# A change to a kernel

A Trainium2 kernel in raw Bass. Each change is traced through the code before it is run; then its result is given, and at the end why.

## The inputs

From the reference program:

~~~python
kernel_name = 'mk_seq_preln_d2_jaxref_r8_2044e9'
~~~

The reference program's inputs, by name, type and shape:

~~~text
L0_attn_hidden_states: float32 [8, 256, 128]
L0_attn_W_qkv: float32 [2048, 128]
L0_attn_conv_w: float32 [2048, 1, 4]
L0_attn_W_z: float32 [1024, 128]
L0_attn_W_b: float32 [16, 128]
L0_attn_W_a: float32 [16, 128]
L0_attn_dt_bias: float32 [16]
L0_attn_A_log: float32 [16]
L0_attn_norm_weight: float32 [64]
L0_attn_W_out: float32 [128, 1024]
L0_ffn_gate_w: float32 [8, 128]
L0_ffn_gate_b: float32 [8]
L0_ffn_w1: float32 [8, 128, 176]
L0_ffn_b1: float32 [8, 176]
L0_ffn_w3: float32 [8, 128, 176]
L0_ffn_b3: float32 [8, 176]
L0_ffn_w2: float32 [8, 176, 128]
L0_ffn_b2: float32 [8, 128]
L0_ffn_sw1: float32 [128, 176]
L0_ffn_sb1: float32 [176]
L0_ffn_sw3: float32 [128, 176]
L0_ffn_sb3: float32 [176]
L0_ffn_sw2: float32 [176, 128]
L0_ffn_sb2: float32 [128]
L1_attn_ln1_g: float32 [128]
L1_attn_ln1_b: float32 [128]
L1_attn_ln2_g: float32 [128]
L1_attn_ln2_b: float32 [128]
L1_attn_Wqkv: float32 [128, 384]
L1_attn_Wo: float32 [128, 128]
L1_attn_W1: float32 [128, 512]
L1_attn_b1: float32 [512]
L1_attn_W2: float32 [512, 128]
L1_attn_b2: float32 [128]
L1_ffn_shared_up: float32 [1, 128, 512]
L1_ffn_shared_down: float32 [1, 512, 128]
L1_ffn_routed_up: float32 [8, 128, 512]
L1_ffn_routed_down: float32 [8, 512, 128]
L1_ffn_router_w: float32 [128, 8]
~~~

## The kernel

This version passes the check below. Parts that the changes do not touch are left out, as marked.

~~~python
from contextlib import ExitStack
import numpy as np
import concourse.bass as bass
from concourse import mybir
F32 = mybir.dt.float32
BF16 = mybir.dt.bfloat16
ALU = mybir.AluOpType
ACT = mybir.ActivationFunctionType
X_AXIS = mybir.AxisListType.X
XY_AXIS = mybir.AxisListType.XY
P = 128
SEQS, SEQ = 8, 256
CH = SEQ // P
PAIRS, G = SEQS // 2, 2 * CH
KH, VH, DH = 8, 16, 64
QK_TILES, V_TILES = 4, 8
MIX = 2 * QK_TILES + V_TILES
NP = MIX // 2
TAPS = 4
BATCH = 4
NB = VH // BATCH
BLOCK = 32
QUADS = P // BLOCK
HEADS = CH * VH
# ... lines 25 to 27 left out
UP0 = 14
AH, AD, AP = 16, 8, 32
# ... lines 30 to 37 stand in the diff
C_END = C_RESET + G * E
ATANH = [1.0 / k for k in (15, 13, 11, 9, 7, 5, 3)]
# ... lines 40 to 58 left out
POOL_STEPS2 = 1
def constants():
# ... lines 61 to 68 stand in the diff
    sin[:, 0::2] *= -1
    for j in range(CH):
        for q, scale in enumerate((AD ** -0.5, 1.0)):
# ... lines 72 to 78 left out
class Steps:
    def __init__(self, engine, sem, seq, per_seq):
        self.engine, self.sem, self.seq, self.per_seq, self.n = engine, sem, seq, per_seq, 0
    def did(self, instruction):
        self.n += 1
        instruction.then_inc(self.sem, 1)
    def settle(self, but=0):
        if self.n > but:
            self.engine.wait_ge(self.sem, self.seq * self.per_seq + self.n - but)
def program(nc, t, out):
    with ExitStack() as ctx:
        def sb(name, shape, dt=F32):
            return ctx.enter_context(nc.sbuf_tensor(name, shape, dt))
# ... lines 92 to 98 stand in the diff
        half_power = sb("half_power", [P, VH * CH])
        w_ba = sb("w_ba", [P, 2 * VH])
        conv_w = sb("conv_w", [P, MIX, TAPS])
        dt_bias = sb("dt_bias", [P, VH])
        a_log = sb("a_log", [P, VH])
        exp_a = sb("exp_a", [P, 2, VH])
# ... lines 105 to 140 left out
        inv = carve(1, [BLOCK, BLOCK])
        inv_tmp = carve(1, [256])
        tt = carve(1, [HEADS, 2 * BLOCK])
        xs32 = carve(1, [HEADS, BLOCK])
        xs64 = carve(1, [HEADS, DH])
        assert taken[1] == AT_MIX
        uc = atc
# ... lines 148 to 158 left out
        w_z = carve(1, [VH * DH])
# ... lines 160 to 162 left out
        hz = carve(1, [CH, VH, DH])
# ... lines 164 to 182 stand in the diff
        v_tok = carve(1, [CH, VH, DH])
        eps = carve(1, [VH, DH])
        w_eps = carve(1, [VH, DH])
        state = carve(1, [QK_TILES, P])
# ... lines 187 to 192 stand in the diff
        logit = sb("logit", [P, G, E])
# ... lines 194 to 223 left out
        pool_pad = sb("pool_pad", [P, 3])
# ... lines 225 to 228 left out
        ps = ctx.enter_context(nc.psum_tensor("ps", [P, 8, 512], F32))
        names = (
            "consts_in small_in w_a_in w_b_in w_c_in w_d_in m_down_in w2r_cleared setup_pool setup_dve setup_act "
# ... lines 232 to 240 stand in the diff
            "pair_loaded ln_var ln_rstd norm_scaled h_ready hT_psum hT_ready "
# ... lines 242 to 249 left out
        def after(engine, name, count):
            if count > 0:
                engine.wait_ge(s[name], count)
        def stages(it):
            return 0 <= it < SEQS, 0 <= it + 1 < SEQS, 0 <= it + 2 < SEQS
        def over_heads(ap, n):
            return ap.unsqueeze(1).to_broadcast([ap.shape[0], n, ap.shape[1]])
        def over_last(ap, n):
            return ap.unsqueeze(2).to_broadcast([ap.shape[0], ap.shape[1], n])
# ... lines 259 to 312 left out
        def _(pool):
# ... lines 314 to 322 left out
            pool.dma_start(w2r[DH:DH + H1R, 1:E:2, :], t["w2r"][DH:DH + H1R, 0:E // 2, :]).then_inc(s["w_b_in"], 16)
# ... lines 324 to 326 left out
            pool.memset(pool_pad[:, 1:2], 0.0).then_inc(s["x_stored"], 1)
# ... lines 328 to 335 stand in the diff
            pool.wait_ge(s["small_in"], 16 * 6)
            pool.tensor_scalar(w_out[:, :, :], w_out[:, :, :], norm_w[:, 0:1], None, ALU.mult)\
                .then_inc(s["norm_scaled"], 1)
            pool.wait_ge(s["consts_in"], 16)
            def inverse_root_of_norm(f):
# ... lines 341 to 357 stand in the diff
                pool.tensor_tensor(o_rstd[:, :], ssq[:, :], half_power[:, 0:VH], ALU.pow).then_inc(s["o_rstd_ready"], 1)
            for it in range(-2, SEQS):
                has_i, has_n, has_f = stages(it)
# ... lines 361 to 378 stand in the diff
                pool.tensor_tensor(rstd[:, lo:hi], var_eps[:, lo:hi], half_power[:, lo:hi], ALU.pow)\
                    .then_inc(s["ln_rstd"], 1)
            def pair_layers(it, more):
# ... lines 382 to 391 left out
                pool.tensor_tensor(x2[:, :, :], x2[:, :, :], h_tok[:, :, :], ALU.add).then_inc(s["h_pool"], 1)
# ... lines 393 to 403 left out
        def _(act):
# ... lines 405 to 417 left out
            act.activation(exp_a[:, :, :], exp_a[:, :, :], ACT.Exp).then_inc(s["setup_act"], 1)
            act.wait_ge(s["setup_pool"], 3)
            def turned_norm(f):
                act.wait_ge(s["d_hT_psum"], f + 1)
                after(act, "z_psum", 4 * (f - 2))
                act.activation(hT3[:, f % 3, :], ps[:, 3, 0:SEQ], ACT.Copy).then_inc(s["d_hT_ready"], 1)
            def exponentials(f):
# ... lines 425 to 434 stand in the diff
                    after(act, "qs_psum", 2 * (f - 1))
                if p == QK_TILES:
                    after(act, "vtok_psum", 4 * f)
                for j in range(2):
                    m = 2 * p + j
                    act.activation(conv_tile(f, m), ps[:, PAIR_BANK[p], j * SEQ:(j + 1) * SEQ], ACT.Copy,
                                   scale=conv_w[:, m, TAPS - 1:TAPS]).then_inc(s["seeded"], 1)
            def silu(f, p):
                act.wait_ge(s["conv_done"], NP * f + p + 1)
# ... lines 444 to 447 left out
                act.activation(both, both, ACT.Silu).then_inc(s["qk_silu" if p < QK_TILES else "v_silu"], 1)
            def v_tokens(n, c, j):
                act.wait_ge(s["vtok_psum"], 4 * n + 2 * c + j + 1)
                after(act, "e_psum", 4 * n)
                act.activation(v_tok[:, c, 8 * j:8 * (j + 1), :], ps[:, 3 + j, :].rearrange("p (a b) -> p a b", b=DH),
                               ACT.Copy).then_inc(s["vtok_ready"], 1)
            def k_tokens(n):
                act.wait_ge(s["ktok_psum"], n + 1)
                after(act, "s_psum", n)
                act.activation(k_tok[:, :, :], ps[:, 3, :].rearrange("p (a b) -> p a b", b=P), ACT.Copy)\
                    .then_inc(s["ktok_ready"], 1)
            def diagonal_blocks(n, c):
                hs = slice(VH * c, VH * (c + 1))
                act.wait_ge(s["at_ready"], CH * NB * n + NB * (c + 1))
                after(act, "b32_psum", 2 * n)
                after(act, "um_blocks", QUADS * n)
                for q in range(QUADS):
                    r = slice(BLOCK * q, BLOCK * (q + 1))
                    act.activation(atc[r, hs, :], at[r, hs, r], ACT.Copy).then_inc(s["atc_ready"], 1)
# ... lines 467 to 472 stand in the diff
                act.wait_ge(s["tt_ready"], n + 1)
                act.activation(tt[BLOCK:2 * BLOCK, :, BLOCK:2 * BLOCK], tt[BLOCK:2 * BLOCK, :, 0:BLOCK], ACT.Copy)\
                    .then_inc(s["t2_ready"], 1)
            def unit_blocks(n, q):
# ... lines 477 to 483 stand in the diff
                after(act, "e_psum", 4 * n)
# ... lines 485 to 492 stand in the diff
                after(act, "b64_psum", 4 * n)
                act.activation(xs64[64:128, hs, :], ps[64:128, LEVEL64[2 * c + g], :].rearrange("p (h d) -> p h d", d=DH), ACT.Copy)\
                    .then_inc(s["x64_ready"], 1)
            def merged64(n, c, g):
                hs = slice(VH * c + 8 * g, VH * c + 8 * (g + 1))
# ... lines 498 to 500 left out
            def solutions(i, c):
                if c == 0:
                    after(act, "o_psum", 4 * i)
                else:
                    act.wait_ge(s["o_psum"], 4 * i + 2)
                    act.wait_ge(s["we_ready"], NB * (i + 1))
# ... lines 507 to 510 left out
            def gate(i, c, j):
# ... lines 512 to 518 stand in the diff
                after(act, "qs_psum", 2 * i)
                act.activation(state[:, :, :], ps[:, 6, :].rearrange("p (a b) -> p a b", b=P), ACT.Copy)\
                    .then_inc(s["s_ready"], 1)
            def squares(i, c):
                act.wait_ge(s["hz_ready"], 4 * i + 2 * (c + 1))
                after(act, "o_var", CH * i + c)
                act.activation(hsq[:, :, :], hz[:, c, :, :], ACT.Square).then_inc(s["hz_sq"], 1)
            def turned_heads(i, c, j):
# ... lines 527 to 531 left out
                act.activation(hzT[:, 4 * j:4 * (j + 1), :], ps[:, (6 if c == 0 else 5 + j), :].rearrange("p (a b) -> p a b", b=P),
                               ACT.Copy).then_inc(s["hzT_ready"], 1)
# ... lines 534 to 561 stand in the diff
                            v_tokens(n, c, j)
# ... lines 563 to 594 left out
                if has_f:
                    silu(f, 0)
                    silu(f, 1)
# ... lines 598 to 609 stand in the diff
            def turned_first(i):
                act.wait_ge(s["hT_psum"], i * N_HT + 1)
                act.activation(hT0, ps[:, 7, :], ACT.Copy).then_inc(s["hT_ready"], 1)
            def pair_layers(it, more):
                def transpose_out(k, gb=None):
                    act.wait_ge(s["hT_psum"], it * N_HT + k + 1)
                    src = ps[:, 7, :]
                    if gb is None:
                        act.activation(hT, src, ACT.Copy).then_inc(s["hT_ready"], 1)
                    else:
                        act.activation(hT, src, ACT.Identity, bias=ln_gb[:, 2 * gb + 1:2 * gb + 2],
                                       scale=ln_gb[:, 2 * gb:2 * gb + 1]).then_inc(s["hT_ready"], 1)
# ... lines 622 to 630 left out
                for k, i in enumerate(UP_ORDER):
                    act.wait_ge(s["up_psum"], it * UP0 + k + 1)
                    act.activation(gate3[k % 4], ps[:, 2 * (k % 3) + 1, :], ACT.Identity,
                                   bias=b3[:, i:i + 1]).then_inc(s["gate_done"], 1)
# ... lines 635 to 688 left out
        def _(pe):
            pe.wait_ge(s["consts_in"], 16)
            pe.wait_ge(s["setup_pool"], 3)
            pe.wait_ge(s["setup_dve"], 2)
            pe.wait_ge(s["w_a_in"], 64)
            pe.wait_ge(s["norm_scaled"], 1)
# ... lines 695 to 733 stand in the diff
                    pe.wait_ge(s["conv_done"], NP * f + p - 1)
# ... lines 735 to 741 stand in the diff
                    pe.wait_ge(s["vtok_ready"], 4 * (n + 1))
                else:
                    pe.wait_ge(s["ktok_ready"], n + 1)
                for j in range(2):
                    m = 2 * p + j
# ... lines 747 to 771 stand in the diff
                    m, r = khead(2 * b + g)
                    mm = pe.matmul(ps[:, 2, 2 * P * g:2 * P * (g + 1)].rearrange("p (q n) -> p q n", q=2),
# ... lines 774 to 788 stand in the diff
                    mm = pe.transpose(ps[:, 3 + j, m * P:(m + 1) * P], mix_v[:, 4 * j + m, c * P:(c + 1) * P], ident)
                mm.then_inc(s["vtok_psum"], 1)
            def k_tokens(n):
                pe.wait_ge(s["vtok_ready"], 4 * n + 3)
                for m in range(QK_TILES):
                    mm = pe.transpose(ps[:, 3, m * P:(m + 1) * P], mix_qk[n % 2][:, QK_TILES + m, 0:P], ident)
                mm.then_inc(s["ktok_psum"], 1)
            def solve32(i, n, c, has_i):
                if c == 0:
                    pe.wait_ge(s["tt_ready"], n + 1)
# ... lines 799 to 912 left out
            for it in range(-2, SEQS):
                has_i, has_n, has_f = stages(it)
                i, n, f = it, it + 1, it + 2
                if has_n:
                    key_products(n, 0)
# ... lines 918 to 969 stand in the diff
                    turn_heads(i, n, 0, 1, has_n)
                if has_f:
# ... lines 972 to 993 left out
                if has_f:
# ... lines 995 to 1007 stand in the diff
                    mm = pe.transpose(ps[:, 7, c * P:(c + 1) * P], h_tok[:, c, :], ident)
# ... lines 1009 to 1211 left out
        def _(dve):
# ... lines 1213 to 1233 left out
            def norm_after(me, src, dst, chunks, prefix, count):
                dve.wait_ge(s[prefix + "ln_rstd"], count)
                for c in range(*chunks):
                    ins = dve.tensor_scalar(dst[:, c, :], src[:, c, :], mv[:, c, 0:1], rstd[:, c:c + 1],
# ... lines 1238 to 1248 left out
            def convolve(me, f, p):
                dve.wait_ge(s["seeded"], f * MIX + 2 * p + 2)
                for sh in range(1, TAPS):
                    if sh > 1:
                        me.settle()
                    for j in range(2):
                        m = 2 * p + j
                        ins = dve.scalar_tensor_tensor(
# ... lines 1257 to 1260 left out
                ins.then_inc(s["conv_done"], 1)
            def exponents(me, i):
# ... lines 1263 to 1284 stand in the diff
                    me.did(dve.tensor_tensor(sp_z[:, :, :], sp_s[:, :, :], sp_s[:, :, :], ALU.mult))
                    me.settle()
                    me.did(dve.tensor_scalar(sp_p[:, :, :], sp_z[:, :, :], ATANH[0], None, ALU.mult))
                    for a in ATANH[1:]:
                        me.settle()
                        me.did(dve.scalar_tensor_tensor(sp_p[:, :, :], sp_p[:, :, :], a, sp_z[:, :, :], ALU.add, ALU.mult))
                if part == 2:
                    me.settle()
                    me.did(dve.scalar_tensor_tensor(sp_p[:, :, :], sp_p[:, :, :], 1.0, sp_s[:, :, :], ALU.add, ALU.mult))
                    me.did(dve.tensor_scalar(pre[:, :, :], pre[:, :, :], 0.0, None, ALU.max))
# ... lines 1295 to 1343 stand in the diff
                    me.did(dve.transpose(inv, atc[:, :, :].rearrange("p b i -> p i b")))
                for j in range(max(first, 1), last):
                    rows = BLOCK - 1 - j
                    tmp = inv_tmp[:, 0:rows * j].rearrange("p (i c) -> p i c", c=j)
                    me.settle()
# ... lines 1349 to 1362 stand in the diff
                hs = slice(8 * g, 8 * (g + 1))
                if g == 0:
                    dve.wait_ge(s["z_done"], 4 * i + 2 * (c + 1))
                dve.wait_ge(s["o_psum"], 4 * i + 2 * c + g + 1)
                o = halves((7, 5)[g])
                if c == 1:
# ... lines 1369 to 1375 stand in the diff
                me.did(dve.tensor_reduce(ssq[:, :], hsq[:, :, :], X_AXIS, ALU.add))
                me.settle()
                dve.tensor_scalar(ssq[:, :], ssq[:, :], 1.0 / DH, 1e-6, ALU.mult, ALU.add).then_inc(s["o_var"], 1)
# ... lines 1379 to 1389 left out
            def take_state(me, i):
# ... lines 1391 to 1405 stand in the diff
                has_i, has_n, has_f = stages(it)
                i, n, f = it, it + 1, it + 2
# ... lines 1408 to 1451 stand in the diff
                    normalise(i, 0)
# ... lines 1453 to 1701 left out
~~~

## The check

Each version is built for the chip and then run in the instruction-level simulator with its race detector on. The run must end, and the outputs must be finite and agree with the reference within bounds. A version can fail by a data race, a semaphore race, a deadlock, NaN or inf, wrong values, a read of memory that it has not written, or a refusal by the build. The simulator fills memory that was never written with NaN and refuses most reads of bytes that still belong to an earlier tile. The race detector takes semaphore waits and drains, with what follows from them, as order. Queue order serves between TensorE's matmuls and transposes, except in the row-tile case below; on another engine it does not order a compute instruction's write after an earlier compute instruction's read, whatever the distance. It also counts as data races, when nothing orders them, two engines on one PSUM bank and 32-partition quadrant, reads included; two matmuls from different row tiles of one tiling mode into one bank and quadrant; and two Pool instructions in which different Q7 cores both read or both write the same 16 partitions, the cores being counted from each operand's start partition. A wait on an engine's compute instruction covers its earlier compute instructions. Most reads of SBUF or PSUM bytes last written under another tensor's name are refused, padding included.

## Change 1, to the kernel above

~~~diff
--- before.py
+++ after.py
@@ -30,8 +30,8 @@
 AG = 4
 HT1 = 4
 NEG = -1e30
-C_ID, C_ID0 = 0, 128
-C_COS = 256
+C_ID, C_UPTO, C_BEYOND = 0, 128, 256
+C_COS = 384
 C_SIN = C_COS + CH * 2 * AD
 C_CAUSAL = C_SIN + CH * 2 * AD
 C_RESET = C_CAUSAL + 128
@@ -61,8 +61,8 @@
     c = np.zeros((P, C_END), np.float32)
     i = np.arange(P)
     c[:, C_ID:C_ID + P] = np.eye(P)
-    c[:, C_ID0:C_ID0 + P] = np.eye(P)
-    c[0, C_ID0] = 0
+    c[:, C_UPTO:C_UPTO + P] = i[:, None] <= i[None, :]
+    c[:, C_BEYOND:C_BEYOND + P] = i[:, None] > i[None, :]
     inv_freq = np.float32(10000.0) ** (-(np.arange(0, AD, 2, dtype=np.float32) / np.float32(AD)))
     theta = np.arange(SEQ, dtype=np.float32)[:, None] * inv_freq[None, :].astype(np.float32)
     cos, sin = np.repeat(np.cos(theta), 2, 1), np.repeat(np.sin(theta), 2, 1)
@@ -92,7 +92,7 @@
         def sem(name):
             return ctx.enter_context(nc.semaphore(name))
         con = sb("con", [P, C_END])
-        ident, ident0 = con[:, C_ID:C_ID + P], con[:, C_ID0:C_ID0 + P]
+        ident, upto, beyond = con[:, C_ID:C_ID + P], con[:, C_UPTO:C_UPTO + P], con[:, C_BEYOND:C_BEYOND + P]
         ident_bf = sb("ident_bf", [P, P], BF16)
         causal_bf = sb("causal_bf", [P, AG, P], BF16)
         reset = con[:, C_RESET:C_END]
@@ -164,19 +164,14 @@
         hT3 = carve(1, [3, SEQ])
         exp_in = sb("exp_in", [P, CH, 2 * VH])
         exp_out = sb("exp_out", [P, CH, 2 * VH])
-        pre = sb("pre", [P, CH, VH])
-        sp_s = sb("sp_s", [P, CH, VH])
-        sp_z = sb("sp_z", [P, CH, VH])
-        sp_p = sb("sp_p", [P, CH, VH])
-        beta = sb("beta", [P, CH, VH])
-        decay = [sb(f"decay{r}", [P, CH, VH]) for r in range(2)]
-        w_last = [sb(f"w_last{r}", [P, VH]) for r in range(2)]
-        log_decay = sb("log_decay", [P, CH, VH])
-        decT = sb("decT", [VH, P])
-        gamT = sb("gamT", [P, P])
+        pre = sb("pre", [P, CH, 2 * VH])
+        sp_s = sb("sp_s", [P, CH, 2 * VH])
+        sp_z = sb("sp_z", [P, CH, 2 * VH])
+        sp_p = sb("sp_p", [P, CH, 2 * VH])
+        log_decay = [sb(f"log_decay{r}", [P, CH, VH]) for r in range(2)]
+        log_beta = [sb(f"log_beta{r}", [P, CH, VH]) for r in range(2)]
+        ends = [sb(f"ends{r}", [P, 2, VH]) for r in range(2)]
         pad = sb("pad", [P, 1])
-        zerosT = sb("zerosT", [VH, P])
-        gam = sb("gam", [P, VH])
         dm = [carve(1, [HEADS, P]) for _ in range(2)]
         um = carve(1, [HEADS, P])
         k_tok = carve(1, [QK_TILES, P])
@@ -187,6 +182,8 @@
         kstate = w_eps
         qstate = carve(1, [VH, DH])
         hsq = carve(1, [VH, DH])
+        gm = [inv[:, 16 * r:16 * (r + 1), :].rearrange("p i j -> p (i j)") for r in range(2)]
+        gm += [xs32[:, 16 * r:16 * (r + 1), :].rearrange("p b d -> p (b d)") for r in range(2)]
         ssq = sb("ssq", [P, VH])
         o_rstd = sb("o_rstd", [P, VH])
         hzT = w_eps[:, :, :].rearrange("p (m a) d -> p m (a d)", a=2)
@@ -232,9 +229,9 @@
             "alog_split "
             "act_step dve_step first_step dve_step2 pool_step2 "
             "x_loaded ln_loaded x_updated x1_stored d_ln_var d_ln_rstd d_h_ready d_hT_psum d_hT_ready "
-            "ba_psum exp_in_ready exp_done logdec_ready decay_ready beta_ready mix_psum seeded "
-            "conv_done qk_silu v_silu z_psum z_done decT_psum gamT_ready gam_psum gam_ready "
-            "ktok_psum ktok_ready vtok_psum vtok_ready diag_ready arow_psum scan_done kk_psum at_ready pt_ready "
+            "ba_psum exp_in_ready exp_done logdec_ready mix_psum seeded "
+            "conv_done qk_silu v_silu z_psum z_done gam_psum gam_ready "
+            "ktok_psum ktok_ready vtok_psum vtok_ready gm_ready sum_psum dm_ready kk_psum at_ready pt_ready "
             "w1_in atc_ready t2_ready tt_ready uc_ready um_blocks a32_psum x32_ready b32_psum u32_ready a64_psum x64_ready "
             "b64_psum u64_ready e_psum e_ready we_ready s_psum s_ready o_psum hz_ready hz_sq o_var o_rstd_ready "
             "merged hn_ready ks_psum r_ready qs_psum qs_done hzT_psum hzT_ready y_psum "
@@ -328,8 +325,7 @@
             pool.memset(pool_pad[:, 2:3], 0.0).then_inc(s["x_final"], 1)
             pool.memset(act_pad[:, :], 0.0).then_inc(s["act_step"], 1)
             pool.memset(rw[:, :, E:E + 1], 1.0)
-            pool.memset(gamT[:, :], 0.0)
-            pool.memset(zerosT[:, :], 0.0).then_inc(s["setup_pool"], 1)
+            pool.memset(pool_pad[:, 0:1], 0.0).then_inc(s["setup_pool"], 1)
             pool.memset(um[:, :, :], 0.0).then_inc(s["setup_pool"], 1)
             pool.memset(tt[:, :, :], 0.0).then_inc(s["setup_pool"], 1)
             pool.wait_ge(s["w_a_in"], 64)
@@ -341,17 +337,22 @@
                 pool.wait_ge(s["d_ln_var"], f + 1)
                 pool.tensor_tensor(rstd[:, 0:CH], var_eps[:, 0:CH], half_power[:, 0:CH], ALU.pow)\
                     .then_inc(s["d_ln_rstd"], 1)
-            def diagonal(f, k):
-                if k % NB == 0:
-                    after(pool, "o_psum", 4 * (f - 2) + 2 * (k // NB + 1))
+            def masked_decays(n, k):
                 c, b = k // NB, k % NB
-                pool.tensor_tensor(dm[f % 2][:, BATCH * k:BATCH * (k + 1), :], over_heads(ident, BATCH),
-                                   over_last(beta[:, c, BATCH * b:BATCH * (b + 1)], P), ALU.mult)\
-                    .then_inc(s["diag_ready"], 1)
+                if k == 0:
+                    pool.wait_ge(s["logdec_ready"], n + 1)
+                    after(pool, "uc_ready", n)
+                if k == 2:
+                    after(pool, "b32_psum", 2 * n)
+                if k >= NB:
+                    pool.wait_ge(s["sum_psum"], CH * NB * n + k - NB + 1)
+                pool.tensor_tensor(gm[k % NB].rearrange("p (h n) -> p h n", h=BATCH), over_heads(upto, BATCH),
+                                   over_last(log_decay[n % 2][:, c, BATCH * b:BATCH * (b + 1)], P), ALU.mult)\
+                    .then_inc(s["gm_ready"], 1)
             def weighted(i, b):
                 pool.wait_ge(s["e_ready"], 4 * i + b // 2 + 1)
                 hs = slice(BATCH * b, BATCH * (b + 1))
-                pool.tensor_tensor(w_eps[:, hs, :], eps[:, hs, :], over_last(w_last[i % 2][:, hs], DH), ALU.mult)\
+                pool.tensor_tensor(w_eps[:, hs, :], eps[:, hs, :], over_last(ends[i % 2][:, 1, hs], DH), ALU.mult)\
                     .then_inc(s["we_ready"], 1)
             def root_of_squares(i, c):
                 pool.wait_ge(s["o_var"], CH * i + c + 1)
@@ -361,18 +362,21 @@
                 i, n, f = it, it + 1, it + 2
                 if has_f:
                     inverse_root_of_norm(f)
+                if has_n:
+                    masked_decays(n, 4)
                 if has_i:
                     after(pool, "y_psum", CH * i)
                     for b in range(NB):
                         weighted(i, b)
+                if has_n:
+                    for k in range(5, CH * NB):
+                        masked_decays(n, k)
+                if has_i:
                     root_of_squares(i, 0)
                     root_of_squares(i, 1)
                 if has_f:
-                    pool.wait_ge(s["beta_ready"], f + 1)
-                    if has_n:
-                        pool.wait_ge(s["tt_ready"], n + 1)
-                    for k in range(CH * NB):
-                        diagonal(f, k)
+                    for k in range(NB):
+                        masked_decays(f, k)
             def inverse_root(i, k):
                 lo, hi = NORMS[k]
                 pool.wait_ge(s["ln_var"], i * N_LN + k + 1)
@@ -425,10 +429,22 @@
                 act.wait_ge(s["exp_in_ready"], f + 1)
                 after(act, "logdec_ready", f)
                 act.activation(exp_out[:, :, :], exp_in[:, :, :], ACT.Exp).then_inc(s["exp_done"], 1)
-            def decays(f):
-                act.wait_ge(s["logdec_ready"], f + 1)
-                after(act, "arow_psum", CH * NB * (f - 1))
-                act.activation(decay[f % 2][:, :, :], log_decay[:, :, :], ACT.Exp).then_inc(s["decay_ready"], 1)
+            def decay_matrix(n, k):
+                c, b = k // NB, k % NB
+                if b == 0:
+                    after(act, "o_psum", 4 * (n - 2) + 2 * (c + 1))
+                act.wait_ge(s["sum_psum"], CH * NB * n + k + 1)
+                for h in range(BATCH):
+                    v = BATCH * b + h
+                    ins = act.activation(dm[n % 2][:, BATCH * k + h, :], ps[:, k % 2, h * P:(h + 1) * P], ACT.Exp,
+                                         bias=log_beta[n % 2][:, c, v:v + 1])
+                ins.then_inc(s["dm_ready"], 1)
+            def chunk_ends(n):
+                act.wait_ge(s["gam_psum"], n + 1)
+                after(act, "qs_done", 2 * (n - 1))
+                after(act, "we_ready", NB * (n - 1))
+                act.activation(ends[n % 2][:, :, :], ps[:, 4, P:P + 2 * VH].rearrange("p (a h) -> p a h", a=2), ACT.Exp)\
+                    .then_inc(s["gam_ready"], 1)
             def seed(f, p):
                 act.wait_ge(s["mix_psum"], NP * f + p + 1)
                 if p == 0:
@@ -467,6 +483,7 @@
             def solved32(n, c):
                 act.wait_ge(s["a32_psum"], 2 * n + c + 1)
                 after(act, "b32_psum", 2 * n)
+                act.wait_ge(s["sum_psum"], CH * NB * (n + 1))
                 act.activation(xs32[:, VH * c:VH * (c + 1), :], ps[:, LEVEL32[c], :].rearrange("p (h d) -> p h d", d=BLOCK), ACT.Copy)\
                     .then_inc(s["x32_ready"], 1)
             def second_block(n):
@@ -477,7 +494,7 @@
                 act.wait_ge(s["uc_ready"], n + 1)
                 after(act, "e_psum", 4 * n)
                 r = slice(BLOCK * q, BLOCK * (q + 1))
-                act.activation(um[r, :, r], uc[r, :, :], ACT.Copy).then_inc(s["um_blocks"], 1)
+                act.activation(um[r, :, r], uc[r, :, :], ACT.Copy, scale=-1.0).then_inc(s["um_blocks"], 1)
             def merged32(n, c):
                 hs = slice(VH * c, VH * (c + 1))
                 act.wait_ge(s["b32_psum"], 2 * n + c + 1)
@@ -485,8 +502,8 @@
                 src = ps[:, LEVEL32[c], :].rearrange("p (h d) -> p h d", d=BLOCK)
                 act.wait_ge(s["t2_ready"], n + 1)
                 act.activation(tt[32:64, hs, 0:32], src[32:64], ACT.Copy)
-                act.activation(um[64:96, hs, 96:128], src[64:96], ACT.Copy)
-                act.activation(um[0:32, hs, 32:64], src[0:32], ACT.Copy).then_inc(s["u32_ready"], 1)
+                act.activation(um[64:96, hs, 96:128], src[64:96], ACT.Copy, scale=-1.0)
+                act.activation(um[0:32, hs, 32:64], src[0:32], ACT.Copy, scale=-1.0).then_inc(s["u32_ready"], 1)
             def solved64(n, c, g):
                 hs = slice(VH * c + 8 * g, VH * c + 8 * (g + 1))
                 act.wait_ge(s["a64_psum"], 4 * n + 2 * c + g + 1)
@@ -512,7 +529,7 @@
                 act.wait_ge(s["z_psum"], 4 * i + 2 * c + j + 1)
                 after(act, "hzT_psum", 4 * (i - 1) + 2 * c + 2)
                 act.activation(hz[:, c, 8 * j:8 * (j + 1), :],
-                               ps[:, 3 + j, :].rearrange("p (a b) -> p a b", b=DH), ACT.Silu)\
+                               ps[:, 2, :].rearrange("p (a b) -> p a b", b=DH), ACT.Silu)\
                     .then_inc(s["z_done"], 1)
             def end_state(i):
                 act.wait_ge(s["s_psum"], i + 1)
@@ -534,28 +551,35 @@
             for it in range(-2, SEQS):
                 has_i, has_n, has_f = stages(it)
                 i, n, f = it, it + 1, it + 2
+                if has_n:
+                    decay_matrix(n, 0)
+                    decay_matrix(n, 1)
                 if has_i:
                     solutions(i, 0)
-                    gate(i, 0, 0)
-                    gate(i, 0, 1)
+                if has_n:
+                    decay_matrix(n, 2)
                 if has_f:
                     turned_norm(f)
+                if has_n:
+                    decay_matrix(n, 3)
+                    chunk_ends(n)
+                    decay_matrix(n, 4)
                 if has_i:
                     end_state(i)
+                if has_n:
+                    decay_matrix(n, 5)
+                    diagonal_blocks(n, 0)
+                if has_f:
+                    exponentials(f)
+                if has_n:
+                    decay_matrix(n, 6)
+                    decay_matrix(n, 7)
+                if has_i:
                     squares(i, 0)
                 if has_n:
-                    diagonal_blocks(n, 0)
-                if has_f:
-                    exponentials(f)
-                if has_n:
                     diagonal_blocks(n, 1)
                 if has_i:
                     solutions(i, 1)
-                if has_f:
-                    decays(f)
-                if has_i:
-                    gate(i, 1, 0)
-                    gate(i, 1, 1)
                 if has_n:
                     for c in range(CH):
                         for j in range(2):
@@ -598,12 +622,18 @@
                     seed(f, 7)
                 if has_n:
                     merged64(n, 1, 1)
+                    gate(n, 0, 0)
                 if has_f:
                     silu(f, 2)
                     silu(f, 3)
+                if has_n:
+                    gate(n, 0, 1)
                 if has_i:
                     turned_heads(i, 1, 0)
                     turned_heads(i, 1, 1)
+                if has_n:
+                    gate(n, 1, 0)
+                    gate(n, 1, 1)
                 if has_f:
                     for p in range(QK_TILES, NP):
                         silu(f, p)
@@ -695,39 +725,33 @@
             for bank in LEVEL32:
                 for h in range(BATCH):
                     pe.transpose(ps[:, bank, h * P:(h + 1) * P], ident, ident)
-            def turn_norm(i, f, has_i):
+            def turn_norm(f):
                 pe.wait_ge(s["d_h_ready"], f + 1)
-                if has_i:
-                    pe.wait_ge(s["z_done"], 4 * i + 1)
-                else:
-                    after(pe, "conv_done", NP * f)
+                after(pe, "conv_done", NP * f - 1)
                 for c in range(CH):
                     mm = pe.transpose(ps[:, 3, c * P:(c + 1) * P], h_tok[:, c, :], ident)
                 mm.then_inc(s["d_hT_psum"], 1)
             def beta_decay(f):
                 pe.wait_ge(s["d_hT_ready"], f + 1)
+                after(pe, "conv_done", NP * f)
                 for c in range(CH):
                     mm = pe.matmul(ps[:, 4, 32 * c:32 * (c + 1)], hT3[:, f % 3, c * P:(c + 1) * P], w_ba[:, :],
                                    start=True, stop=True)
                 mm.then_inc(s["ba_psum"], 1)
-            def turn_decay(n):
-                pe.transpose(ps[0:VH, 4, P:2 * P], decay[n % 2][:, 1, :], ident).then_inc(s["decT_psum"], 1)
-            def turn_gamma(n):
-                pe.wait_ge(s["gamT_ready"], n + 1)
-                pe.transpose(ps[:, 4, 2 * P:3 * P], gamT[:, :], ident).then_inc(s["gam_psum"], 1)
-            def gate(i, f, has_f, c, j):
-                if c == 0:
-                    after(pe, "conv_done", min(NP * (i + 2), NP * SEQS) - 1 + j)
-                    after(pe, "vtok_ready", 4 * (i + 1))
-                    after(pe, "ktok_ready", i + 1)
-                elif j == 0 and has_f:
-                    pe.wait_ge(s["d_hT_ready"], f + 1)
-                elif j == 0:
-                    pe.wait_ge(s["z_done"], 4 * i + 1)
+            def chunk_ends(n):
+                pe.wait_ge(s["logdec_ready"], n + 1)
+                after(pe, "conv_done", NP * (n + 1))
+                pe.matmul(ps[:, 4, P:P + VH], upto, log_decay[n % 2][:, 1, :], start=True, stop=True)
+                pe.matmul(ps[:, 4, P + VH:P + 2 * VH], beyond, log_decay[n % 2][:, 0, :], start=True, stop=False)
+                pe.matmul(ps[:, 4, P + VH:P + 2 * VH], ident, log_beta[n % 2][:, 0, :], start=False, stop=True)\
+                    .then_inc(s["gam_psum"], 1)
+            def gate(n, c, j):
+                if c == 0 and j == 0:
+                    after(pe, "conv_done", min(NP * (n + 1) + 3, NP * SEQS))
+                    pe.wait_ge(s["pt_ready"], CH * NB * (n + 1))
                 else:
-                    pe.wait_ge(s["z_done"], 4 * i + 2)
-                    after(pe, "gam_ready", min(i + 2, SEQS))
-                pe.matmul(ps[:, 3 + j, :], hT3[:, i % 3, c * P:(c + 1) * P], w_z[:, 512 * j:512 * (j + 1)],
+                    pe.wait_ge(s["z_done"], 4 * n + 2 * c + j)
+                pe.matmul(ps[:, 2, :], hT3[:, n % 3, c * P:(c + 1) * P], w_z[:, 512 * j:512 * (j + 1)],
                           start=True, stop=True).then_inc(s["z_psum"], 1)
             def project(f, p, n, has_n):
                 if p >= 5:
@@ -735,7 +759,7 @@
                 elif not has_n:
                     pe.wait_ge(s["exp_in_ready"], f + 1)
                 elif p < 2:
-                    pe.wait_ge(s["scan_done"], CH * NB * n + p + 7)
+                    pe.wait_ge(s["dm_ready"], CH * NB * n + p + 7)
                 elif p == 2:
                     pe.wait_ge(s["pt_ready"], CH * NB * (n + 1))
                 elif p == 3:
@@ -747,25 +771,23 @@
                     mm = pe.matmul(ps[:, PAIR_BANK[p], j * SEQ:(j + 1) * SEQ], w_mix[:, m * P:(m + 1) * P], hT3[:, f % 3, :],
                                    start=True, stop=True)
                 mm.then_inc(s["mix_psum"], 1)
-            def decay_rows(n, k):
-                c, b = k // NB, k % NB
-                if k == 0:
-                    pe.wait_ge(s["decay_ready"], n + 1)
+            def decay_sums(n, k):
                 if k < 2:
                     pe.wait_ge(s["conv_done"], NP * n + k + 1)
                 else:
-                    pe.wait_ge(s["scan_done"], CH * NB * n + k - 1)
-                for h in range(BATCH):
-                    v = BATCH * b + h
-                    mm = pe.matmul(ps[:, k % 2, h * P:(h + 1) * P], decay[n % 2][:, c, v:v + 1].to_broadcast([P, P]), ident0,
-                                   start=True, stop=True)
-                mm.then_inc(s["arow_psum"], 1)
+                    pe.wait_ge(s["dm_ready"], CH * NB * n + k - 1)
+                pe.matmul(ps[:, k % 2, :].rearrange("p (h n) -> p h n", h=BATCH), causal_bf[:, 0, :],
+                          over_heads(ident_bf[:, :], BATCH), start=True, stop=False, skip_group_check=True)
+                pe.wait_ge(s["gm_ready"], CH * NB * n + k + 1)
+                pe.matmul(ps[:, k % 2, :], beyond, gm[k % NB], start=False, stop=True, skip_group_check=True)\
+                    .then_inc(s["sum_psum"], 1)
             def key_products(n, k):
                 c, b = k // NB, k % NB
                 cs = slice(c * P, (c + 1) * P)
                 if k == 0:
                     pe.wait_ge(s["qk_silu"], QK_TILES * (n + 1))
                     pe.wait_ge(s["conv_done"], NP * n + 3)
+                    after(pe, "z_done", 4 * n)
                 else:
                     pe.wait_ge(s["pt_ready"], CH * NB * n + k)
                 for g in range(2):
@@ -774,15 +796,15 @@
                                    mix_qk[n % 2][r:r + DH, QK_TILES + m, cs], mix_qk[n % 2][r:r + DH, m::QK_TILES, cs],
                                    start=True, stop=True)
                 mm.then_inc(s["kk_psum"], 1)
-            def v_tokens(i, n, f, c, j, has_i):
+            def v_tokens(n, f, c, j, has_f):
                 if c == 0 and j == 0:
                     pe.wait_ge(s["v_silu"], (NP - QK_TILES) * (n + 1))
-                    if has_i:
-                        pe.wait_ge(s["z_done"], 4 * (i + 1))
-                    else:
+                    if has_f:
                         pe.wait_ge(s["d_hT_ready"], f + 1)
                 elif c == 0:
                     pe.wait_ge(s["gam_ready"], n + 1)
+                    if has_f:
+                        pe.wait_ge(s["exp_in_ready"], f + 1)
                 else:
                     pe.wait_ge(s["vtok_ready"], 4 * n + j + 1)
                 for m in range(4):
@@ -918,52 +940,46 @@
                 if has_i:
                     solve(i, 0)
                 if has_n:
-                    decay_rows(n, 2)
+                    decay_sums(n, 2)
                     key_products(n, 1)
-                if has_i:
-                    gate(i, f, has_f, 0, 0)
-                    gate(i, f, has_f, 0, 1)
-                if has_f:
-                    turn_norm(i, f, has_i)
-                if has_n:
-                    decay_rows(n, 3)
+                if has_f:
+                    turn_norm(f)
+                if has_n:
+                    decay_sums(n, 3)
                     key_products(n, 2)
                 if has_i:
                     outputs(i, 0)
-                    pe.wait_ge(s["z_done"], 4 * i + 2)
+                if has_n:
+                    chunk_ends(n)
                 if has_f:
                     beta_decay(f)
                 if has_n:
-                    turn_decay(n)
-                    decay_rows(n, 4)
+                    decay_sums(n, 4)
                     key_products(n, 3)
                 if has_i:
                     end_state(i)
                 if has_n:
-                    decay_rows(n, 5)
+                    decay_sums(n, 5)
                     key_products(n, 4)
-                    turn_gamma(n)
                 if has_i:
                     pe.wait_ge(s["s_ready"], i + 1)
                     from_state(i, QK_TILES, (7, 5), (("hz_ready", 4 * i + 1), ("hz_ready", 4 * i + 2)), "ks_psum")
                 if has_n:
-                    decay_rows(n, 6)
+                    decay_sums(n, 6)
                     key_products(n, 5)
                 if has_i:
                     from_state(i, 0, (6, 7), (("s_ready", i + 1), ("r_ready", 2 * i + 1)), "qs_psum")
                 if has_n:
-                    decay_rows(n, 7)
+                    decay_sums(n, 7)
                     key_products(n, 6)
                     key_products(n, 7)
                 if has_i:
                     solve(i, 1)
-                    gate(i, f, has_f, 1, 0)
-                    gate(i, f, has_f, 1, 1)
                     outputs(i, 1)
                 if has_n:
                     for c in range(CH):
                         for j in range(2):
-                            v_tokens(i, n, f, c, j, has_i)
+                            v_tokens(n, f, c, j, has_f)
                     k_tokens(n)
                 if has_i:
                     turn_heads(i, n, 0, 0, has_n)
@@ -995,13 +1011,21 @@
                     project(f, 7, n, has_n)
                 if has_n:
                     merge64(n, 1, 1)
-                if has_f:
-                    decay_rows(f, 0)
-                    decay_rows(f, 1)
+                    gate(n, 0, 0)
+                if has_f:
+                    decay_sums(f, 0)
+                    decay_sums(f, 1)
+                if has_n:
+                    gate(n, 0, 1)
                 if has_i:
                     turn_heads(i, n, 1, 0, has_n)
                     turn_heads(i, n, 1, 1, has_n)
+                if has_n:
+                    gate(n, 1, 0)
+                if has_i:
                     project_out(i, n, 1, has_n)
+                if has_n:
+                    gate(n, 1, 1)
             def turn_first(i):
                 pe.wait_ge(s["h_ready"], i * N_LN + 1)
                 for c in range(G):
@@ -1263,22 +1287,20 @@
                 dve.wait_ge(s["ba_psum"], i + 1)
                 after(dve, "exp_done", i)
                 ba = ps[:, 4, 0:CH * 2 * VH].rearrange("p (c n) -> p c n", c=CH)
-                me.did(dve.tensor_scalar(exp_in[:, :, 0:VH], ba[:, :, 0:VH], -1.0, 88.0, ALU.mult, ALU.min))
-                me.did(dve.tensor_tensor(pre[:, :, :], ba[:, :, VH:2 * VH], over_heads(dt_bias[:, :], CH), ALU.add))
+                me.did(dve.tensor_scalar(pre[:, :, 0:VH], ba[:, :, 0:VH], -1.0, None, ALU.mult))
+                me.did(dve.tensor_tensor(pre[:, :, VH:2 * VH], ba[:, :, VH:2 * VH], over_heads(dt_bias[:, :], CH), ALU.add))
                 me.settle()
-                dve.scalar_tensor_tensor(exp_in[:, :, VH:2 * VH], pre[:, :, :], -1.0, pre[:, :, :], ALU.mult, ALU.min)\
+                dve.scalar_tensor_tensor(exp_in[:, :, :], pre[:, :, :], -1.0, pre[:, :, :], ALU.mult, ALU.min)\
                     .then_inc(s["exp_in_ready"], 1)
             def log_decays(me, i, part):
-                u = exp_out[:, :, VH:2 * VH]
+                u = exp_out[:, :, :]
+                ld = log_decay[i % 2][:, :, :]
                 if part == 0:
                     dve.wait_ge(s["exp_done"], i + 1)
                     me.did(dve.tensor_scalar(sp_s[:, :, :], u, 2.0, None, ALU.add))
-                    after(dve, "diag_ready", CH * NB * i)
-                    me.did(dve.tensor_scalar(beta[:, :, :], exp_out[:, :, 0:VH], -1.0, -1.0, ALU.mult, ALU.add))
-                    me.settle(1)
+                    me.settle()
                     me.did(dve.reciprocal(sp_s[:, :, :], sp_s[:, :, :]))
                     me.settle()
-                    dve.reciprocal(beta[:, :, :], beta[:, :, :]).then_inc(s["beta_ready"], 1)
                 if part == 1:
                     me.did(dve.tensor_tensor(sp_s[:, :, :], sp_s[:, :, :], u, ALU.mult))
                     me.settle()
@@ -1295,49 +1317,28 @@
                     me.settle()
                     me.did(dve.scalar_tensor_tensor(sp_p[:, :, :], sp_p[:, :, :], 2.0, pre[:, :, :], ALU.mult, ALU.add))
                     me.settle()
-                    after(dve, "decay_ready", i)
-                    me.did(dve.tensor_tensor(log_decay[:, :, :], sp_p[:, :, :], over_heads(exp_a[:, 0, :], CH), ALU.mult))
-                    me.settle()
-                    me.did(dve.tensor_scalar(log_decay[:, :, :], log_decay[:, :, :], 1e4, -1.0, ALU.min, ALU.mult))
-                    me.settle()
-                    me.did(dve.tensor_tensor(log_decay[:, :, :], log_decay[:, :, :], over_heads(exp_a[:, 1, :], CH), ALU.mult))
-                    me.settle()
-                    dve.tensor_scalar(log_decay[:, :, :], log_decay[:, :, :], -200.0, None, ALU.max)\
-                        .then_inc(s["logdec_ready"], 1)
-            def scan(me, n, k):
-                heads = slice(BATCH * k, BATCH * (k + 1))
-                dve.wait_ge(s["diag_ready"], CH * NB * n + k + 1)
-                dve.wait_ge(s["arow_psum"], CH * NB * n + k + 1)
-                d = dm[n % 2][:, heads, :].rearrange("p h n -> p (h n)")
-                dve.tensor_tensor_scan(d, ps[:, k % 2, :], d, 0.0, ALU.mult, ALU.add).then_inc(s["scan_done"], 1)
-                if k < NB:
-                    if k == 0:
-                        after(dve, "we_ready", NB * (n - 1))
-                    dve.wait_ge(s["scan_done"], CH * NB * n + k + 1)
-                    me.did(dve.tensor_copy(w_last[n % 2][:, heads], dm[n % 2][:, heads, P - 1]))
+                    after(dve, "gm_ready", CH * NB * (i - 1))
+                    after(dve, "gam_psum", i - 1)
+                    after(dve, "dm_ready", CH * NB * (i - 1))
+                    me.did(dve.tensor_scalar(log_beta[i % 2][:, :, :], sp_p[:, :, 0:VH], -1.0, None, ALU.mult))
+                    me.did(dve.tensor_tensor(ld, sp_p[:, :, VH:2 * VH], over_heads(exp_a[:, 0, :], CH), ALU.mult))
+                    me.settle()
+                    me.did(dve.tensor_scalar(ld, ld, 1e4, -1.0, ALU.min, ALU.mult))
+                    me.settle()
+                    me.did(dve.tensor_tensor(ld, ld, over_heads(exp_a[:, 1, :], CH), ALU.mult))
+                    me.settle()
+                    dve.tensor_scalar(ld, ld, -200.0, None, ALU.max).then_inc(s["logdec_ready"], 1)
             def products(me, n, k):
                 heads = slice(BATCH * k, BATCH * (k + 1))
                 dve.wait_ge(s["kk_psum"], CH * NB * n + k + 1)
-                dve.wait_ge(s["scan_done"], CH * NB * n + k + 1)
+                dve.wait_ge(s["dm_ready"], CH * NB * n + k + 1)
                 if k == 0:
                     after(dve, "a64_psum", 4 * n)
                 qk = ps[:, 2, :].rearrange("p (k q n) -> p k q n", k=2, q=2)
                 d = dm[n % 2][:, heads, :].rearrange("p (k v) n -> p k v n", k=2)
                 dve.tensor_tensor(at[:, heads, :].rearrange("p (k v) n -> p k v n", k=2),
                                   qk[:, :, 1:2, :].to_broadcast([P, 2, 2, P]), d, ALU.mult).then_inc(s["at_ready"], 1)
-                if k < NB:
-                    me.settle()
                 dve.tensor_tensor(d, qk[:, :, 0:1, :].to_broadcast([P, 2, 2, P]), d, ALU.mult).then_inc(s["pt_ready"], 1)
-            def gamma(me, n):
-                dve.wait_ge(s["decT_psum"], n + 1)
-                after(dve, "gam_psum", n)
-                me.did(dve.tensor_copy(decT[:, :], ps[0:VH, 4, P:2 * P]))
-                me.settle()
-                dve.tensor_tensor_scan(gamT[0:VH, :], decT[:, :], zerosT[:, :], 1.0, ALU.mult, ALU.add)\
-                    .then_inc(s["gamT_ready"], 1)
-            def gamma_tokens(n):
-                dve.wait_ge(s["gam_psum"], n + 1)
-                dve.tensor_copy(gam[:, :], ps[:, 4, 2 * P:2 * P + VH]).then_inc(s["gam_ready"], 1)
             def steps_of_inverse(me, n, first, last):
                 if first == 0:
                     dve.wait_ge(s["atc_ready"], 2 * QUADS * (n + 1))
@@ -1349,14 +1350,15 @@
                     me.did(dve.tensor_tensor(tmp, inv[:, j + 1:BLOCK, j:j + 1].to_broadcast([P, rows, j]),
                                              inv[:, j:j + 1, 0:j].to_broadcast([P, rows, j]), ALU.mult))
                     me.settle()
-                    me.did(dve.tensor_tensor(inv[:, j + 1:BLOCK, 0:j], inv[:, j + 1:BLOCK, 0:j], tmp, ALU.add))
+                    me.did(dve.tensor_tensor(inv[:, j + 1:BLOCK, 0:j], inv[:, j + 1:BLOCK, 0:j], tmp, ALU.subtract))
             def turned_inverse(me, n):
-                me.did(dve.memset(inv.rearrange("p i j -> p (i j)")[:, 0:BLOCK * BLOCK:BLOCK + 1], 1.0))
+                me.did(dve.memset(inv.rearrange("p i j -> p (i j)")[:, 0:BLOCK * BLOCK:BLOCK + 1], -1.0))
                 me.settle()
                 dve.transpose(tt[:, :, 0:BLOCK].rearrange("p b j -> p j b"), inv.rearrange("p i j -> p j i"))\
                     .then_inc(s["tt_ready"], 1)
                 dve.transpose(uc.rearrange("p b i -> p i b"), inv).then_inc(s["uc_ready"], 1)
-            g16 = over_last(gam[:, :], DH)
+            def g16(i, hs):
+                return over_last(ends[i % 2][:, 0, hs], DH)
             def halves(bank):
                 return ps[:, bank, :].rearrange("p (h d) -> p h d", d=DH)
             def gated(me, i, c, g):
@@ -1369,7 +1371,7 @@
                     me.did(dve.tensor_tensor(qstate[:, hs, :], o, qstate[:, hs, :], ALU.add))
                     me.settle()
                     o = qstate[:, hs, :]
-                dve.scalar_tensor_tensor(hz[:, c, hs, :], o, -DH ** -0.5, hz[:, c, hs, :], ALU.mult, ALU.mult)\
+                dve.scalar_tensor_tensor(hz[:, c, hs, :], o, DH ** -0.5, hz[:, c, hs, :], ALU.mult, ALU.mult)\
                     .then_inc(s["hz_ready"], 1)
             def sum_squares(me, i, c):
                 dve.wait_ge(s["hz_sq"], CH * i + c + 1)
@@ -1391,15 +1393,17 @@
                 for g in range(2):
                     hs = slice(8 * g, 8 * (g + 1))
                     dve.wait_ge(s["ks_psum"], 2 * i + g + 1)
-                    me.did(dve.tensor_tensor(kstate[:, hs, :], halves((7, 5)[g]), g16[:, hs, :], ALU.mult))
-                    me.settle()
-                    dve.tensor_tensor(v_tok[:, 1, hs, :], v_tok[:, 1, hs, :], kstate[:, hs, :], ALU.add)\
+                    if g == 0:
+                        dve.wait_ge(s["gam_ready"], i + 1)
+                    me.did(dve.tensor_tensor(kstate[:, hs, :], halves((7, 5)[g]), g16(i, hs), ALU.mult))
+                    me.settle()
+                    dve.tensor_tensor(v_tok[:, 1, hs, :], v_tok[:, 1, hs, :], kstate[:, hs, :], ALU.subtract)\
                         .then_inc(s["r_ready"], 1)
             def query_state(me, i):
                 for g in range(2):
                     hs = slice(8 * g, 8 * (g + 1))
                     dve.wait_ge(s["qs_psum"], 2 * i + g + 1)
-                    dve.tensor_tensor(qstate[:, hs, :], halves((6, 7)[g]), g16[:, hs, :], ALU.mult)\
+                    dve.tensor_tensor(qstate[:, hs, :], halves((6, 7)[g]), g16(i, hs), ALU.mult)\
                         .then_inc(s["qs_done"], 1)
             me = Steps(dve, s["first_step"], 0, 0)
             for it in range(-2, SEQS):
@@ -1408,44 +1412,35 @@
                 if has_f:
                     prepare(me, f, 0)
                 if has_n:
-                    scan(me, n, 0)
-                    scan(me, n, 1)
                     products(me, n, 0)
                 if has_f:
                     prepare(me, f, 1)
                 if has_n:
-                    scan(me, n, 2)
                     products(me, n, 1)
-                    scan(me, n, 3)
                     products(me, n, 2)
                 if has_i:
                     gated(me, i, 0, 0)
                     gated(me, i, 0, 1)
                 if has_n:
-                    scan(me, n, 4)
                     products(me, n, 3)
                 if has_f:
                     exponents(me, f)
                 if has_n:
-                    gamma(me, n)
-                    scan(me, n, 5)
                     products(me, n, 4)
-                    scan(me, n, 6)
+                if has_i:
+                    take_state(me, i)
+                if has_n:
+                    products(me, n, 5)
                 if has_f:
                     log_decays(me, f, 0)
                 if has_i:
-                    take_state(me, i)
-                if has_n:
-                    products(me, n, 5)
-                    scan(me, n, 7)
-                if has_i:
                     query_state(me, i)
+                if has_f:
+                    log_decays(me, f, 1)
                 if has_n:
                     products(me, n, 6)
                     products(me, n, 7)
-                    gamma_tokens(n)
-                if has_f:
-                    log_decays(me, f, 1)
+                if has_f:
                     log_decays(me, f, 2)
                 if has_i:
                     sum_squares(me, i, 0)
~~~

### Trace

1. The hunks, in order.
- Constants: `ident0` gives way to `upto` and `beyond`; `con` grows by 128 columns.
- Buffers: `pre`, `sp_*` double in width. New are `log_decay[2]`, `log_beta[2]`, `ends[2]`. `gm[0..1]` alias `inv` and `gm[2..3]` alias `xs32`.
- Semaphores: `gm_ready`, `sum_psum`, `dm_ready` are new. Pool setup keeps three `setup_pool` increments.
- Pool: `masked_decays` writes `gm`; `weighted` reads `ends[:, 1]`; the loop is reordered.
- ACT: `decay_matrix` reads banks 0 and 1 and writes `dm`. `chunk_ends` reads bank 4 and writes `ends`. `solved32` gains a wait. The `um` copies in `unit_blocks` and `merged32` get scale -1. `gate` moves to bank 2 and to stage n.
- PE: `turn_norm`, `beta_decay`, `gate` and `v_tokens` get new waits; `chunk_ends` (bank 4) and `decay_sums` (banks k % 2) are new.
- DVE: softplus runs on both halves; `scan`, `gamma` and `gamma_tokens` go; three signs change; the loop is reordered.

2. The `gm` aliases. Does Pool overwrite `inv` or `xs32` while they are in use?
- k = 0 waits for `uc_ready` n. That is the last transpose out of `inv` for sequence n-1.
- k = 2 waits for `b32_psum` 2n.
- k ≥ 4 waits for `sum_psum` 8n+k-3. For n = 0, k = 4 this is 1, the matmul that read `gm[0]`.
- The next DVE write of `inv` waits for `atc_ready` 8(n+1), raised by `diagonal_blocks(n, 1)`. ACT issues that after `decay_matrix(n, 7)`, which waited for `sum_psum` 8n+8.
- `solved32` waits for `sum_psum` 8(n+1) before it writes `xs32`.
Both aliases are ordered in both directions. Each `gm` piece is 512 values, and all carves belong to one tensor.

3. Banks 0 and 1. `decay_sums(n, k)` for k ≥ 2 waits for `dm_ready` 8n+k-1, the ACT read of k-2 in the same bank. For k < 2 the old `conv_done` wait stays. `project` p < 2 waits for `dm_ready` 8n+7 and 8n+8, which are the reads for k = 6 (bank 0) and k = 7 (bank 1). The first matmul starts the group over all 512 columns and the second adds to it. The counts match.

4. Bank 2. The sequence is gate matmul, ACT Silu, next gate, chained by `z_done` 4n+2c+j. `key_products(n, 0)` waits for `z_done` 4n, which covers the four gates of n-1. `gate(n, 0, 0)` waits for `pt_ready` 8(n+1) and `conv_done` 8(n+1)+3. For n = 7 the min gives 64, already reached. ACT issues `silu(f, 2)` (it waits for `conv_done` 8f+3) before `gate(n, 0, 1)`. The hz write for `gate(n, 1, 0)` waits for `hzT_psum` 4n, and PE issues `turn_heads(i, n, 1, 1)` first. No cycle forms here.

5. Bank 4, what goes with the removed lines. PE formerly ran `pe.wait_ge(s["z_done"], 4 * i + 2)` before `beta_decay` and `turn_decay`. The old c = 0 gate waited for `conv_done`, `vtok_ready` and `ktok_ready`. Now `chunk_ends(n)` and `beta_decay(f)` wait for `conv_done` 8(n+1), all convolutions of sequence n. `v_tokens` of the prior trip is behind that wait: `project` p = 3 and 4 wait for `vtok_ready` or `ktok_ready`. So the earlier users of bank 4 are covered.

6. Bank 4 inside one trip has four accesses:
- (a) PE `chunk_ends(n)` writes columns 128..160 and raises `gam_psum`.
- (b) PE `beta_decay(f)` writes columns 0..64 and raises `ba_psum`.
- (c) ACT `chunk_ends(n)` reads `ps[:, 4, P:P + 2 * VH]` after `gam_psum` n+1.
- (d) DVE `exponents(f)` reads `ps[:, 4, 0:64]` after `ba_psum` f+1.
All four span 128 partitions, so all four quadrants. The Trainium skill, "PSUM — Partial Sum Buffer", states that two engines on one bank and quadrant collide even at disjoint columns, reads against reads included. Each pair needs an order.

7. Is (b) ordered against (c)? Take it = -1, n = 0, f = 1. `beta_decay(1)` waits for `d_hT_ready` 2 and `conv_done` 8. `d_hT_ready` 2 comes from `turned_norm(1)`. The ACT order is `turned_norm(f)`, `decay_matrix(n, 3)`, `chunk_ends(n)`, so that increment precedes (c) and cannot cover it. No `gam_ready` wait stands before (b); the only PE wait on it is later, in `v_tokens` with c = 0, j = 1.
In the other direction, (c) waits for `gam_psum` 1 (raised by (a), issued before (b)). `qs_done` and `we_ready` have counts ≤ 0 here. Earlier ACT waits reach `sum_psum` 4, from `decay_sums(0, 3)`, which PE issues before (a). The first ACT wait that covers (b) is `sum_psum` 5 in `decay_matrix(0, 4)`, after (c). Neither access is ordered before the other.

8. Is (c) ordered against (d)? DVE reaches `exponents(1)` after `products(0, 3)`. That waits for `dm_ready` 4, from `decay_matrix(0, 3)`, which ACT issues just before (c). It also waits for `kk_psum` 4 from `key_products(0, 3)`; PE issues that after `decay_sums(0, 4)`, which waited only for `dm_ready` 3 and `gm_ready` 5. `exp_done` 1 belongs to the earlier trip. So the ACT read and the DVE read of bank 4 are unordered too.
In the passing version both readers of bank 4 (`gamma`, `exponents`) were DVE instructions. `turn_decay` came after `beta_decay` on PE, so `decT_psum` covered the `beta_decay` write. The new order puts the PE `chunk_ends` first and moves the reader to ACT.

9. Middle and last trips. At it = 3 (n = 4, f = 5), (c) adds waits for `qs_done` 6 and `we_ready` 12, both from earlier trips, so the gap is the same. At it = 6 (n = 7) `has_f` is false, (b) and (d) are absent, and the pair disappears. The gap exists for n = 0..6.

10. Remaining places.
- `ends[n % 2]` is rewritten after `qs_done` 2(n-1) and `we_ready` 4(n-1). `take_state` waits for `gam_ready` i+1.
- `weighted` relies on `e_ready`, from ACT `solutions(i, 0)`, a trip after `chunk_ends(i)`.
- `log_decay` and `log_beta` are rewritten after `gm_ready`, `gam_psum` and `dm_ready` of sequence i-2. `logdec_ready` follows `log_beta` on DVE.
- The mask matmul adds the transpose of `causal_bf[:, 0, :]`. Its fill, its orientation and the setup of `ident_bf` lie in lines left out, so the values cannot be checked.
- Beta changes from negative to positive, and the `subtract`, -1 diagonal and `scale=-1.0` edits follow that change consistently.
- The space total cannot be formed from the printed lines.

11. Weighing. No printed wait forms a cycle, and the trip it = -2 touches bank 4 only from PE and DVE, in order. The first fault comes at it = -1. The ACT Exp read of bank 4 in `chunk_ends(0)` has no semaphore order with the `beta_decay(1)` matmuls, nor with the DVE reads in `exponents(1)`. This lack of order holds on every schedule and is met before any output is compared. The forecast is a PSUM bank conflict reported as a data race.

Verdict before the run: it fails with a data race (chance of passing: 6 in 100).

### Result

The version failed with a data race.

~~~text
PsumBankConflict: PSUM bank conflict (core 0): Activation READ(ps) and the earlier PE WRITE(ps) both use PSUM bank 4, partitions 0-31, and nothing orders them: the earlier instruction is PE instruction #49 and engine Activation is only synchronized with PE instructions through #47.
Prior Instruction I-2962 :  PE Matmult out=[dt.float32@ps_set+2080:[[4096, 128], [1, 32]]] in=[dt.float32@w_ba_set:[[32, 128], [1, 32]], dt.float32@arena_set+24192:[[44032, 128], [1, 128]]] start_tensor_calc=True stop_tensor_calc=True tile_size=(128, 128) tile_position=(0, 0)  update:S[ba_psum]++1
Current Instruction I-564 : ACT Activation wait:S[gam_psum]>=1 out=[dt.float32@ends0_set:[[32, 128], [1, 32]]] in=[dt.float32@ps_set+2176:[[4096, 128], [1, 32]], 0, 1, 0] func=ActivationFunctionType.Exp  update:S[gam_ready]++1
~~~

## Trying a fix

Steps 6 to 8 found this. PE #49 is `beta_decay(1)` (update `ba_psum`, `ps` offset 2080); the ACT Exp from offset 2176 is `chunk_ends(0)`, covered only through PE #47. A wait on `gam_ready` before `beta_decay` must order that read ahead of both the PE write and the DVE read.

~~~diff
--- before.py
+++ after.py
@@ -735,4 +735,5 @@
                 pe.wait_ge(s["d_hT_ready"], f + 1)
                 after(pe, "conv_done", NP * f)
+                after(pe, "gam_ready", f)
                 for c in range(CH):
                     mm = pe.matmul(ps[:, 4, 32 * c:32 * (c + 1)], hT3[:, f % 3, c * P:(c + 1) * P], w_ba[:, :],
~~~

With f = n + 1, `gam_ready` f places the ACT read before the `beta_decay` matmuls, and `ba_psum` carries that order to `exponents`. For f = 0 the wait vanishes. ACT needs only PE's earlier `chunk_ends`, `decay_sums(n, 3)` and `turn_norm(f)`, plus counts of prior trips, so no printed cycle appears. The remaining risk is a second fault hidden behind this one, in the aliases, bank 2 or the unseen mask setup. Chance of passing: 72 in 100.

The patched version passed the check.

The pass confirms that the one added wait closes the reported conflict and that no deadlock or second fault follows in the check; the patched version was not run on a chip. It cures the fault. PE runs its queue in order, so the wait also holds the PE instructions behind `beta_decay` in that trip, such as `decay_sums(n, 4)`, until the Exp read is done. The wait could also stand before the call `beta_decay(f)`. The forecast's "ACT needs only" is too narrow: `solutions(i, 0)` precedes that read, and its lines are partly left out.

## Why change 1 failed

The rule is in the check, the message and the Trainium skill, "PSUM — Partial Sum Buffer": two engines on one bank and quadrant collide even at disjoint columns. In the passing kernel the results of `beta_decay`, `turn_decay` and `turn_gamma` were read by DVE alone, in `exponents`, `gamma` and `gamma_tokens`. `turn_decay` followed `beta_decay`, so `decT_psum` covered the `beta_decay` write. On a chip, the skill states, an overlap raises `PSUM_COLLISION` and colliding reads mostly return wrong data (not run).

The trace in hindsight. Step 7 decided it. Step 8's second pair, the ACT read against DVE `exponents`, is not reported; the patched version orders it too, through `gam_ready` and then `ba_psum`.

Step 11 is likely false (`PAIR_BANK` is left out) in "the trip it = -2 touches bank 4 only from PE and DVE": `project` p = 3 or 4 waits for `vtok_ready` or `ktok_ready`, so one of them likely writes bank 4, which ACT `seed` reads after `mix_psum`.

Step 8 is false in "both readers of bank 4 (`gamma`, `exponents`) were DVE instructions": DVE `gamma_tokens` read the bank too, and so did ACT, in `gate` and `v_tokens` with j = 1. The finding about the pair does not rest on that sentence.

Step 1 miscounts: four DVE signs change, not three (two `subtract`, the -1.0 diagonal, `DH ** -0.5`). Step 6's "four accesses" is too few: `v_tokens` with j = 1 writes and reads `ps[:, 3 + j]` in the same trip, behind `gam_ready` and `exp_in_ready`. Step 5 rested on the left-out `PAIR_BANK`, step 2's "one tensor" on the left-out `carve`, step 10's `e_ready` on left-out lines of `solutions`. The patched version keeps the mask, signs and aliases, which settles step 10's value and space doubts for the simulator.

To carry over. When a PSUM result moves to a reader on another engine, or its matmul moves ahead of another matmul into the same bank, list every access to that bank in the trip. Accesses by two engines that share a 32-partition quadrant of the bank need an order, from semaphore waits or drains and what follows from them, whatever the columns. The reader's wait covers only the matmuls up to the one that raised it.
